# A change to a kernel

A Trainium2 kernel in Tile. Each change is traced through the code before it is run; then its result is given, and at the end why.

## The inputs

From the reference program:

~~~python
kernel_name = 'mk_seq_postln_d2_jaxref_r8_47fc44'
~~~

The reference program's inputs, by name, type and shape:

~~~text
L0_attn_hidden_states: float32 [4, 256, 256]
L0_attn_Wq: float32 [3072, 256]
L0_attn_Wk: float32 [3072, 256]
L0_attn_Wv: float32 [2048, 256]
L0_attn_Wo: float32 [256, 2048]
L0_ffn_W1: float32 [1024, 256]
L0_ffn_W2: float32 [256, 1024]
L0_ffn_W3: float32 [1024, 256]
L1_attn_norm1_w: float32 [256]
L1_attn_wq: float32 [256, 128]
L1_attn_wk: float32 [256, 128]
L1_attn_wv: float32 [256, 256]
L1_attn_w_ig: float32 [256, 8]
L1_attn_b_ig: float32 [8]
L1_attn_w_fg: float32 [256, 8]
L1_attn_b_fg: float32 [8]
L1_attn_w_og: float32 [256, 256]
L1_attn_mh_w: float32 [256]
L1_attn_w_out: float32 [256, 256]
L1_attn_norm2_w: float32 [256]
L1_attn_w_gate: float32 [256, 1024]
L1_attn_w_up: float32 [256, 1024]
L1_attn_w_down: float32 [1024, 256]
L1_ffn_w_gate: int8 [256, 1024]
L1_ffn_w_up: int8 [256, 1024]
L1_ffn_w_down: int8 [1024, 256]
L1_ffn_s_gate: float32 [1024]
L1_ffn_s_up: float32 [1024]
L1_ffn_s_down: float32 [256]
~~~

## The kernel

This version passes the check below. Parts that the changes do not touch are left out, as marked.

~~~python
import contextlib
import itertools
import math
from contextlib import ExitStack
import concourse.bass as bass
import concourse.tile as tile
from concourse import mybir
from concourse._compat import with_exitstack
F32 = mybir.dt.float32
I32 = mybir.dt.int32
F32R = mybir.dt.float32r
AF = mybir.ActivationFunctionType
ALU = mybir.AluOpType
AX = mybir.AxisListType
P = 128
B, S, D = 4, 256, 256
NT = B * S
NJ = NT // P
KC = D // P
H0, DN, DR = 16, 128, 64
NPAIR = H0 // 2
FF = 1024
NH = FF // P
HALF = NT // 2
NJH = HALF // P
H1, DQK, DV1 = 8, 16, 32
HG = H1 // 2
CAP = 15.0
LN_EPS = 1e-5
RMS_EPS = 1e-6
NEG = -1e30
RSQRT_MAGIC = float(0x5F3759DF)
SWAP = [i ^ 1 for i in range(32)]
@with_exitstack
def tile_two_layers(ctx: ExitStack, tc: tile.TileContext, a: dict, out: bass.AP):
    nc = tc.nc
    const = ctx.enter_context(tc.tile_pool(name="const", bufs=1))
    small = ctx.enter_context(tc.tile_pool(name="small", bufs=3))
    psum = ctx.enter_context(tc.tile_pool(name="psum", bufs=2, space=bass.MemoryType.PSUM))
    def bank(tag):
        return psum.tile([P, 512], F32, tag=tag, name=f"ps_{tag}")
    def rsqrt(v, n, scale, eps):
        ve = small.tile([P, n], F32, tag="rs_v", name="rs_v")
        nc.vector.tensor_scalar(ve, v, scale, eps, ALU.mult, ALU.add)
        sh = small.tile([P, n], I32, tag="rs_sh", name="rs_sh")
        nc.vector.tensor_single_scalar(sh, ve.bitcast(I32), 1, ALU.logical_shift_right)
        y = small.tile([P, n], F32, tag="rs_y", name="rs_y")
        nc.vector.tensor_scalar(y.bitcast(I32), sh, -1.0, RSQRT_MAGIC, ALU.mult, ALU.add)
        nc.vector.tensor_scalar_mul(ve, ve, -0.5)
        t = small.tile([P, n], F32, tag="rs_t", name="rs_t")
# ... lines 51 to 54 left out
        return y
    def mm_k(ps, lhs, rhs, n):
        for i in range(n):
            last = nc.tensor.matmul(ps, lhsT=lhs(i), rhs=rhs(i), start=(i == 0), stop=(i == n - 1))
        return last
    wts = tc.alloc_tile_pool(name="wts", bufs=1, side="right")
    attn = tc.alloc_tile_pool(name="attn", bufs=2)
    xT = attn.tile([P, KC, NT], F32, tag="xT", name="xT", bufs=1)
    zeros = lambda n: nc.const_aps.tensor(0.0, [P, n])
    ps = bank("pt")
    for _ in range(5):
        nc.tensor.matmul(ps[:, 0:256], lhsT=zeros(P), rhs=zeros(256), start=True, stop=True)
    cst = const.tile([P, 1024], F32, tag="cst", name="cst")
    def load_tables():
        for h in range(2):
            for x in range(2):
                rows = slice(h * DR + x, (h + 1) * DR, 2)
                src = a["cst"][h * DR + x * 32 : h * DR + (x + 1) * 32, 0:512]
                nc.sync.dma_start(cst[rows, 0:512], src)
    def load_pair(p):
        w = attn.tile([P, KC, 3 * 384], F32, tag="w", name="w_qkv", bufs=2)
        if p == 0:
# ... lines 77 to 82 left out
            nc.sync.dma_start(cst[:, 512:1024], a["cst"][:, 640:1152])
        else:
            nc.sync.dma_start(w[:, :, 0:1024], a["w_qkv"][p])
        wr = attn.tile([P, KC, 2, P], F32, tag="wr", name="w_rot")
# ... lines 87 to 93 left out
    def load_output(p):
        wo = attn.tile([P, 2, D], F32, tag="wo", name="w_o")
        nc.sync.dma_start(wo, a["w_o"][p])
        return wo
# ... lines 98 to 100 left out
    nc.sync.dma_start(xT[:, :, HALF:], a["xT"][:, :, HALF:])
    w_os = {0: load_output(0)}
    cos, sin = cst[:, 0:256], cst[:, 256:512]
    had = cst[:, 512:640]
    mask = cst[:, 640:768]
    ident = cst[:, 896:1024]
    acc = [wts.tile([P, NJH, D], F32, tag=f"acc{n}", name=f"acc{n}") for n in range(2)]
    for n in range(2):
        nc.sync.dma_start(acc[n], a["x"][:, n * NJH : (n + 1) * NJH, :])
    weights[1], w_os[1] = load_pair(1), load_output(1)
    def ff_weight(name, engine=nc.sync, dtype=F32):
        tiled = [P, NH, D] if name in ("w2", "w_down", "q_down") else [P, KC, FF]
        t = wts.tile(tiled, dtype, tag="ff", name=name, bufs=7)
        src = a[name]
        engine.dma_start(t, src.bitcast(mybir.dt.int8) if src.dtype == I32 else src)
        return t
    xsum = wts.tile([P, 2, 4, S], F32, tag="ff", name="xsum", bufs=7)
    wsums = [wts.tile([P, 4, 4 * P], F32, tag="ff", name=f"wsum{k}", bufs=7) for k in range(2)]
    w2b = wts.tile([P, NH, D], F32, tag="ff", name="w2b", bufs=7)
    w2, w1, w3 = (ff_weight(k) for k in ("w2", "w1", "w3"))
    QSCALE = 1.0 / math.sqrt(DN)
    RSCALE = 1.0 / math.sqrt(DR)
    rotated = {}
    QB, XB = P // 32, S // 32
    nothing = lambda: None
    def projections(h):
        p, n = divmod(h, 2)
        w, wr = weights[p]
        qn = attn.tile([P, 2, HALF], F32, tag="qn", name="qn")
        kn = attn.tile([P, 2, HALF], F32, tag="kn", name="kn")
        qr = attn.tile([P, HALF], F32, tag="qr", name="qr")
        kr = attn.tile([P, HALF], F32, tag="kr", name="kr")
        v = attn.tile([P, NJH, 2 * P], F32, tag="v", name="v")
        def product(wcols):
            ps = bank("mm")
            mm_k(ps, wcols, lambda i: xT[:, i, n * HALF : (n + 1) * HALF], KC)
            return ps
        def rope(k, scale, dst):
            ps = product(lambda i: wr[:, i, k, :])
            raw = attn.tile([P, HALF], F32, tag="raw", name="rope_raw", bufs=3)
            nc.scalar.mul(raw, ps, scale)
            swp = attn.tile([P, HALF], F32, tag="swp", name="rope_swp", bufs=3)
            nc.vector.stream_shuffle(swp, raw, SWAP)
            by_b = lambda t: t.rearrange("p (b s) -> p b s", s=S)
            cs, sn = (t.unsqueeze(1).to_broadcast([P, 2, S]) for t in (cos, sin))
            nc.gpsimd.tensor_tensor(by_b(raw), by_b(raw), cs, ALU.mult)
            nc.gpsimd.tensor_tensor(by_b(swp), by_b(swp), sn, ALU.mult)
            rotated[h] = nc.gpsimd.tensor_tensor(dst, raw, swp, ALU.add)
        def nope_q2():
            ps = [bank("mm") for _ in range(2)]
            for i in range(KC):
                for e in range(2):
                    nc.tensor.matmul(
                        ps[e], lhsT=w[:, i, e * P : (e + 1) * P], rhs=xT[:, i, n * HALF : (n + 1) * HALF],
                        start=(i == 0), stop=(i == KC - 1),
                    )
            for e in range(2):
                nc.scalar.mul(qn[:, e, :], ps[e], QSCALE)
        def nope_q(e):
            ps = product(lambda i: w[:, i, e * P : (e + 1) * P])
            return nc.scalar.mul(qn[:, e, :], ps, QSCALE)
        def nope_k(e):
            ps = product(lambda i: w[:, i, 384 + e * P : 384 + (e + 1) * P])
            return nc.scalar.copy(kn[:, e, :], ps)
        def values(jj):
            ps = bank("mm")
            for t in range(2):
                j = n * NJH + 2 * jj + t
                mm_k(
                    ps[:, t * 256 : (t + 1) * 256],
                    lambda i: xT[:, i, j * P : (j + 1) * P],
                    lambda i: w[:, i, 768:1024],
                    KC,
                )
            return nc.vector.tensor_copy(
                v[:, 2 * jj : 2 * jj + 2, :], ps.rearrange("p (t d) -> p t d", t=2)
            )
        units = [lambda: rope(0, RSCALE, qr), lambda: rope(1, 1.0, kr)]
        units += [lambda e=e: nope_q(e) for e in range(2)] if h else [nope_q2, nothing]
        units += [lambda e=e: nope_k(e) for e in range(2)]
        units += [lambda jj=jj: values(jj) for jj in range(2)]
        return (qn, kn, qr, kr, v), units
    def input_sums(n):
        tok = lambda b: slice((2 * n + b) * S, (2 * n + b + 1) * S)
        one, two, three, four = (xsum[:, n, m, :] for m in range(4))
        nc.vector.tensor_tensor(one, xT[:, 0, tok(1)], xT[:, 0, tok(0)], ALU.subtract)
        nc.vector.tensor_tensor(two, xT[:, 1, tok(1)], one, ALU.subtract)
        nc.vector.tensor_tensor(three, xT[:, 1, tok(1)], xT[:, 0, tok(1)], ALU.subtract)
        return nc.vector.tensor_tensor(four, xT[:, 1, tok(0)], two, ALU.subtract)
    def weight_sums(p):
        w, wr = weights[p]
        sums = wsums[p % 2]
        plain = lambda i, c: w[:, i, :].rearrange("p (g c x) -> p g c x", g=3, c=3)[:, :, c, :]
        rot = lambda i, c: wr[:, i, c, :]
        for at, three in (
            (lambda m: sums[:, m, 0:384].rearrange("p (g x) -> p g x", g=3), plain),
            (lambda m: sums[:, m, 384:512], rot),
        ):
            nc.vector.tensor_tensor(at(0), three(0, 1), three(1, 1), ALU.add)
            nc.vector.tensor_tensor(at(1), at(0), three(0, 0), ALU.subtract)
            nc.vector.tensor_tensor(at(2), three(0, 0), three(0, 1), ALU.subtract)
            nc.vector.tensor_tensor(at(3), three(1, 0), at(1), ALU.subtract)
    def fast_projections(h):
        p, n = divmod(h, 2)
        w, wr = weights[p]
        qn = attn.tile([P, 2, HALF], F32, tag="qn", name="qn")
        kn = attn.tile([P, 2, HALF], F32, tag="kn", name="kn")
        qr = attn.tile([P, HALF], F32, tag="qr", name="qr")
        kr = attn.tile([P, HALF], F32, tag="kr", name="kr")
        v = attn.tile([P, NJH, 2 * P], F32, tag="v", name="v")
        batch = lambda b: slice(b * S, (b + 1) * S)
        raw = []
        def rotary(c, b):
            if not raw:
                raw.extend(attn.tile([P, HALF], F32, tag="raw", name="rope_raw", bufs=3) for _ in range(2))
            return raw[c][:, batch(b)]
        def turn(c):
            swp = attn.tile([P, HALF], F32, tag="swp", name="rope_swp", bufs=3)
            with tc.issue_after(settled["softmax"].ins):
                nc.vector.stream_shuffle(swp, raw[c], SWAP)
            by_b = lambda t: t.rearrange("p (b s) -> p b s", s=S)
            cs, sn = (t.unsqueeze(1).to_broadcast([P, 2, S]) for t in (cos, sin))
            nc.gpsimd.tensor_tensor(by_b(raw[c]), by_b(raw[c]), cs, ALU.mult)
            nc.gpsimd.tensor_tensor(by_b(swp), by_b(swp), sn, ALU.mult)
            rotated[h] = nc.gpsimd.tensor_tensor((qr, kr)[c], raw[c], swp, ALU.add)
        def group(which):
            at = (0, 384, 768, None)[which]
            if which == 3:
                block = lambda c, i: wr[:, i, c, :]
            else:
                block = lambda c, i: w[:, i, at + c * P : at + (c + 1) * P]
            dst = (
                lambda c, b: qn[:, c, batch(b)],
# ... lines 234 to 239 left out
        def factors(g, m):
            which, block = g[0], g[1]
            tok = lambda i, b: xT[:, i, (2 * n + b) * S : (2 * n + b + 1) * S]
            s = lambda k: wsums[p % 2][:, k - 1, which * P : (which + 1) * P]
            t = lambda k: xsum[:, n, k - 1, :]
            return {
                1: lambda: (block(0, 0), tok(0, 0)),
                2: lambda: (block(0, 1), tok(1, 0)),
                3: lambda: (s(4), tok(1, 1)),
                4: lambda: (block(1, 1), t(4)),
                5: lambda: (s(1), t(1)),
                6: lambda: (s(2), t(2)),
                7: lambda: (s(3), t(3)),
            }[m]()
        def pair_of_groups(tag, which):
            groups = [group(x) for x in which]
            found = {}
            def products(name, m, start):
                if start and name not in found:
                    found[name] = bank(tag)
                ps = found[name]
                for k, g in enumerate(groups):
                    wt, x = factors(g, m)
                    if g[0] == 2:
                        for j in range(2):
                            nc.tensor.matmul(
                                ps[:, k * S + j * P : k * S + (j + 1) * P],
                                lhsT=x[:, j * P : (j + 1) * P], rhs=wt,
                                start=(start and not k and not j), stop=True, skip_group_check=True,
                            )
                    else:
                        nc.tensor.matmul(
                            ps[:, k * S : (k + 1) * S], lhsT=wt, rhs=x,
                            start=(start and not k), stop=True, skip_group_check=True,
                        )
            def seen(name, k, g):
                ps = found[name][:, k * S : (k + 1) * S]
                return ps.rearrange("p (j d) -> p j d", j=2) if g[0] == 2 else ps
            def copy(c, b):
                for k, g in enumerate(groups):
                    scale = g[3][c]
                    if scale == 1.0:
                        last = nc.scalar.copy(g[2](c, b), seen("x", k, g))
                    else:
                        last = nc.scalar.mul(g[2](c, b), seen("x", k, g), scale)
                return last
            def add(c, b):
                for k, g in enumerate(groups):
                    scale, to = g[3][c], g[2](c, b)
                    if scale == 1.0:
                        last = nc.vector.tensor_tensor(to, seen("y", k, g), to, ALU.add)
                    else:
                        last = nc.vector.scalar_tensor_tensor(
                            to, seen("y", k, g), scale, to, ALU.mult, ALU.add
                        )
                return last
            def first():
                products("x", 1, True)
                return copy(0, 0)
            def second():
                products("y", 2, True)
                return add(0, 0)
            def sixth():
                products("x", 6, False)
                return copy(1, 0)
            def seventh():
                products("y", 7, True)
            def fifth():
                products("x", 5, False)
                last = copy(1, 1)
                add(1, 1)
                return last
            def third():
                products("x", 3, False)
                last = copy(0, 1)
                if 3 in which:
                    turn(0)
                return last
            def fourth():
                products("y", 4, False)
                add(1, 0)
                if 3 in which:
                    turn(1)
# ... lines 323 to 326 left out
    def scores(t, batches):
        qn, kn, qr, kr, _ = t
        ps = {bb: [bank(("sc", "pt")[bb]) for _ in range(2)] for bb in batches}
        queries = lambda bb, qt: slice(bb * S + qt * P, bb * S + (qt + 1) * P)
        keys = lambda bb: slice(bb * S, (bb + 1) * S)
        for bb in batches:
            for e in range(2):
                for qt in range(2):
                    nc.tensor.matmul(
                        ps[bb][e][:, qt * S : (qt + 1) * S],
                        lhsT=qn[:, e, queries(bb, qt)], rhs=kn[:, e, keys(bb)],
                        start=(qt == 0), stop=False, skip_group_check=True,
                    )
        for bb in batches:
            for qt in range(2):
                for e in range(2):
                    rows = slice(e * DR, (e + 1) * DR)
                    nc.tensor.matmul(
                        ps[bb][e][:, qt * S : (qt + 1) * S],
                        lhsT=qr[rows, queries(bb, qt)], rhs=kr[rows, keys(bb)],
                        start=False, stop=(qt == 1), skip_group_check=True,
                    )
        return ps
    def maxima(ps):
        nmax = small.tile([P, 2], F32, tag="nmax", name="nmax", bufs=5)
        nc.vector.tensor_reduce(
            nmax, ps.rearrange("p (t k) -> p t k", t=2), AX.X, ALU.max, negate=True
        )
        return nmax
    def exponentials(ps, nmax):
        pr = attn.tile([P, 2, S], F32, tag="pr", name="pr", bufs=5)
        rsum = small.tile([P, 2], F32, tag="rsum", name="rsum", bufs=5)
        for qt in range(2):
            nc.scalar.activation(
                pr[:, qt, :], ps[:, qt * S : (qt + 1) * S], AF.Exp,
                bias=nmax[:, qt : qt + 1], accum_out=rsum[:, qt : qt + 1],
            )
        return pr, rsum
    def normalized(pr, rsum):
        rinv = small.tile([P, 2], F32, tag="rinv", name="rinv")
        nc.vector.reciprocal(rinv, rsum)
        for qt in range(2):
            nc.vector.tensor_scalar(
                pr[:, qt, :], pr[:, qt, :], rinv[:, qt : qt + 1], None, ALU.mult
            )
        return pr
    def block_transposed(pr, e, cross):
        return nc.vector.transpose(cross[:, :, e], pr.rearrange("p t (x i) -> p x t i", i=32))
    def spread(cross):
        prT = attn.tile([P, 2, 2, QB, 2, 2, 32], F32, tag="prT", name="prT")
        for c in range(QB):
            for r in range(QB):
                nc.sync.dma_start(
                    prT[32 * r : 32 * r + 32, :, :, c],
                    cross[32 * c : 32 * c + 32, :, r : XB : QB],
                )
        return {
            bb: [lambda kt, bb=bb, e=e: prT[:, bb, kt, :, e].rearrange("p c t q -> p t c q") for e in range(2)]
            for bb in range(2)
        }
    def crossing():
        return attn.tile([P, 2, XB, 2, 2, 32], F32, tag="cross", name="cross")
    def transposed_probs(pr):
        ps = bank("pt")
        for kt in range(2):
            for qt in range(2):
                nc.tensor.transpose(
                    ps[:, kt * S + qt * P : kt * S + (qt + 1) * P],
                    pr[:, qt, kt * P : (kt + 1) * P],
                    ident,
                )
        prT = attn.tile([P, 2, S], F32, tag="raw", name="prT_pe", bufs=3)
        nc.scalar.copy(prT, ps.rearrange("p (t q) -> p t q", t=2))
        return lambda kt: prT[:, kt, :]
    def weighted(t, bb, e, probs, po):
        mm_k(
            po[:, e * S : (e + 1) * S],
            lambda i: t[4][:, 2 * bb + i, e * P : (e + 1) * P],
            probs,
            2,
        )
    def output_product(h, bb, po):
        oT = attn.tile([P, 2, S], F32, tag="oT", name="oT")
        nc.scalar.copy(oT, po.rearrange("p (e s) -> p e s", e=2))
        p, n = divmod(h, 2)
        def halves():
            ps = bank("mm")
            for t in range(2):
                mm_k(
                    ps[:, t * D : (t + 1) * D],
                    lambda i: oT[:, i, t * P : (t + 1) * P],
                    lambda i: w_os[p][:, i, :],
                    2,
                )
                if not t:
                    yield
            rows = acc[n][:, 2 * bb : 2 * bb + 2, :]
            yield nc.vector.tensor_tensor(rows, ps.rearrange("p (t d) -> p t d", t=2), rows, ALU.add)
        steps = halves()
        return lambda: next(steps, None)
    settled = {}
    behind = lambda ins: tc.issue_after(ins.ins)
    def first_block(t, units):
        u = iter(units)
        unit = lambda: next(u, nothing)()
        ps = scores(t, (0, 1))
        crossed = crossing()
        def finish(bb, e, found):
            return block_transposed(normalized(*found), e, crossed[:, bb])
        top = [maxima(ps[0][e]) for e in range(2)]
        for e in range(2):
            done = finish(0, e, exponentials(ps[0][e], top[e]))
            evicted = unit()
        with behind(done):
            top = [maxima(ps[1][e]) for e in range(2)]
        with behind(evicted):
            found = [exponentials(ps[1][e], top[e]) for e in range(2)]
        unit()
        unit()
        for e in range(2):
            done = finish(1, e, found[e])
        with behind(done):
            for n in range(2):
                settled["block"] = input_sums(n)
        return spread(crossed)
    ORDER = "A1 A2 V00 A6 V01 A7 A5 B1 B2 A3 A4 B6 B7 V10 B5 V11 O0 B3 O0 B4 O1 O1".split()
    ORDER1 = "A1 A2 B1 B2 A6 A7 B6 B7 A5 B5 V00 A3 V01 A4 B3 B4 V10 V11 O0 O0 O1 O1".split()
    def fast_block(h, t, probs, prev, steps):
        ps = scores(t, (0, 1))
        crossed = crossing()
        po, outs, last = {}, {}, {}
        top = [maxima(ps[bb][e]) for bb in range(2) for e in range(2)]
        found = [exponentials(ps[0][0], top[0])]
        def finish(k):
            bb, e = divmod(k, 2)
            return block_transposed(normalized(*found[k]), e, crossed[:, bb])
        finish(0)
        for step in ORDER1 if h == 1 else ORDER:
            if step[0] == "V":
                bb, e = int(step[1]), int(step[2])
                if not e:
                    po[bb] = bank("ot")
                weighted(prev, bb, e, probs[bb][e], po[bb])
                if e:
                    outs[bb] = output_product(h - 1, bb, po[bb])
            elif step[0] == "O":
                settled["block"] = outs[int(step[1])]()
            else:
                last[step] = steps[step]()
            if step == "A1":
                found.append(exponentials(ps[0][1], top[1]))
            elif step == "A2":
                with behind(last["A2"]):
                    finish(1)
                with behind(last["A1"]):
                    found.append(exponentials(ps[1][0], top[2]))
            elif step == "A6":
                with behind(last["A6"]):
                    found.append(exponentials(ps[1][1], top[3]))
            elif step == "A7":
                finish(2)
            if step in ("A5", "B2") and "A5" in last and "B2" in last:
                with behind(last["B2"]):
                    settled["softmax"] = finish(3)
                out = spread(crossed)
        return out
    NB = 2 * NPAIR
    tiles, units = projections(0)
    after_it, more = projections(1)
    for u in units[2:6] + units[0:2] + units[6:] + more[0:4]:
        u()
    units = more[4:]
    probs, prev = None, None
    for h in range(NB - 1):
        for p in range(1, NPAIR):
            if h == max(1, 2 * p - 2):
                with tc.issue_after(settled["block"].ins):
                    weight_sums(p)
        probs = fast_block(h, tiles, probs, prev, units) if h else first_block(tiles, units)
        if h % 2 == 0:
            if 0 < h < NB - 2:
                w_os[h // 2 + 1] = load_output(h // 2 + 1)
            if h // 2 + 2 < NPAIR:
                weights[h // 2 + 2] = load_pair(h // 2 + 2)
        prev, tiles = tiles, after_it
        if h + 2 < NB:
            after_it, units = fast_projections(h + 2)
    ps = {}
    prs = {}
    rest = []
    for bb in range(2):
        ps.update(scores(tiles, (bb,)))
        top = [maxima(ps[bb][e]) for e in range(2)]
        prs[bb] = [normalized(*exponentials(ps[bb][e], top[e])) for e in range(2)]
        po = bank("ot")
        for e in range(2):
            weighted(prev, bb, e, probs[bb][e], po)
        rest.append(output_product(NB - 2, bb, po))
    for f in rest:
        f()
        f()
    src, dst = w2, w2b
    with tc.issue_after(rotated[6].ins):
        for h in (1, 2, 4):
            pairs = [(c, c + h) for c in range(NH) if not c & h]
            for lo, hi in pairs:
                nc.gpsimd.tensor_tensor(dst[:, lo, :], src[:, lo, :], src[:, hi, :], ALU.add)
# ... lines 534 to 536 left out
    for c in range(NH // 2):
        ps = bank("sc")
        nc.tensor.matmul(
            ps, lhsT=had, rhs=src[:, 2 * c : 2 * c + 2, :].rearrange("p c d -> p (c d)"),
            start=True, stop=True,
        )
        nc.scalar.mul(
# ... lines 544 to 547 left out
    for bb in range(2):
        po = bank("ot")
        for e, got in enumerate([transposed_probs(pr) for pr in prs[bb]]):
            weighted(tiles, bb, e, got, po)
        rest.append(output_product(NB - 1, bb, po))
    for f in rest:
        f()
        f()
    attn.release()
    late = ctx.enter_context(tc.tile_pool(name="late", bufs=1))
    work = ctx.enter_context(tc.tile_pool(name="work", bufs=2))
    mix = tc.alloc_tile_pool(name="mix", bufs=1, side="right")
    dram = ctx.enter_context(tc.tile_pool(name="dram", bufs=1, space=bass.MemoryType.DRAM))
    halves = range(2)
    turns = {"d": itertools.cycle(("mm", "sc")), "m": itertools.cycle(("pt", "ot"))}
    def bank(tag):
        return psum.tile([P, 512], F32, tag=next(turns[tag]), name=f"ps_{tag}")
    def load(name, shape):
        t = late.tile(list(shape), F32, tag=name, name=name)
        nc.sync.dma_start(t, a[name])
        return t
    w_if = late.tile([P, KC, 64], F32, tag="w_if", name="w_if")
    nc.gpsimd.memset(w_if, 0.0)
    nc.sync.dma_start(w_if[:, :, 0:40], a["w_if"])
    b_if = late.tile([P, 1], F32, tag="b_if", name="b_if")
    nc.gpsimd.memset(b_if, 0.0)
    for bb in range(2):
# ... lines 575 to 579 left out
    w_qk = late.tile([P, KC, 2, P], F32, tag="w_qk", name="w_qk")
# ... lines 581 to 589 left out
    s_down = late.tile([P, D], F32, tag="s_down", name="s_down")
    nc.sync.dma_start(s_down, a["s_down"].partition_broadcast(P))
    xb = [work.tile([P, NJH, D], F32, tag=f"xb{n}", name=f"xb{n}", bufs=1) for n in halves]
    xs = [work.tile([P, NJH, D], F32, tag=f"xs{n}", name=f"xs{n}", bufs=1) for n in halves]
    hos = xs
    def feature_major(n):
        return work.tile([P, KC, HALF], F32, tag="fm", name=f"fm{n}")
    def hidden(n, pool):
        return pool.tile([P, NH, HALF], F32, tag="hT", name=f"hT{n}")
    def statistics(rows, mv):
        st = small.tile([P, 6], F32, tag="ln_st", name="ln_st")
        nc.vector.bn_stats(st, rows)
        nc.vector.bn_aggr(mv, st)
    def layernorm(src, dst, nj=NJH):
        mv = small.tile([P, nj, 2], F32, tag="ln_mv", name="ln_mv")
        for j in range(nj):
            statistics(src[:, j, :], mv[:, j, :])
        rstd = rsqrt(mv[:, :, 1], nj, 1.0, LN_EPS)
        for j in range(nj):
            nc.vector.tensor_scalar(
                dst[:, j, :], src[:, j, :], mv[:, j, 0:1], rstd[:, j : j + 1],
                ALU.subtract, ALU.mult,
            )
    def rmsnorm(src, dst):
        ss = small.tile([P, NJH], F32, tag="rms_ss", name="rms_ss")
        for j in range(NJH):
            junk = work.tile([P, D], F32, tag="junk", name="junk")
            nc.scalar.activation(junk, src[:, j, :], AF.Square, accum_out=ss[:, j : j + 1])
        rstd = rsqrt(ss, NJH, 1.0 / D, RMS_EPS)
        for j in range(NJH):
            nc.vector.tensor_scalar(
                dst[:, j, :], src[:, j, :], rstd[:, j : j + 1], None, ALU.mult
            )
    def transposed(src, dst, tag, weight=None):
        for c in range(KC):
            pt = bank(tag)
            for j in range(NJH):
                nc.tensor.transpose(
                    pt[:, j * P : (j + 1) * P], src[:, j, c * P : (c + 1) * P], ident
                )
            if weight is None:
                evicted = nc.scalar.copy(dst[:, c, :], pt)
            else:
                evicted = nc.vector.tensor_scalar(dst[:, c, :], pt, weight[:, c : c + 1], None, ALU.mult)
        return evicted
    evictions = []
    chained = []
    def glu(xT, wg, wu, hT, tag):
        for c in range(NH):
            cols = slice(c * P, (c + 1) * P)
            pg, pu = bank(tag), bank(tag)
            mm_k(pg, lambda i: wg[:, i, cols], lambda i: xT[:, i, :], KC)
            yield 1.7
            mm_k(pu, lambda i: wu[:, i, cols], lambda i: xT[:, i, :], KC)
            g = work.tile([P, HALF], F32, tag="glu_g", name="glu_g")
            evictions.append(nc.scalar.activation(g, pg, AF.Tanh, scale=0.5))
            nc.vector.scalar_tensor_tensor(g, g, 1.0, pg, ALU.add, ALU.mult)
            nc.vector.tensor_tensor(hT[:, c, :], pu, g, ALU.mult)
            yield 1.7
    def down(hT, wd, j, tag, rows):
        po = bank(tag)[:, :D]
        for i in range(NH):
            nc.tensor.matmul(
                po, lhsT=hT[:, i, j * P : (j + 1) * P], rhs=wd[:, i, :], start=(i == 0), stop=(i == NH - 1)
            )
            if i == NH // 2 - 1:
                yield 1.7
        with tc.issue_after(chained[-1].ins) if chained else contextlib.nullcontext():
            nc.vector.scalar_tensor_tensor(rows, po, 0.5, rows, ALU.mult, ALU.add)
        yield 1.7
    def ffn0(n, tag):
        fm, hT = feature_major(n), hidden(n, hid)
        layernorm(acc[n], acc[n])
        yield 0.0
        transposed(acc[n], fm, tag)
        yield 0.9
        yield from glu(fm, w1, w3, hT, tag)
        for j in range(NJH):
            yield from down(hT, w2h, j, tag, acc[n][:, j, :])
        layernorm(acc[n], xb[n])
    def ffn1(n, tag):
        h2 = work.tile([P, NJH, D], F32, tag="hin", name=f"h2_{n}")
# ... lines 672 to 674 left out
        evicted = transposed(h2, fm, tag, vecs[:, 4:6])
        with tc.issue_after(evicted.ins):
            for j in range(NJH):
                nc.vector.tensor_tensor(xs[n][:, j, :], acc[n][:, j, :], xb[n][:, j, :], ALU.add)
        yield 0.9
        yield from glu(fm, w_gate, w_up, hT, tag)
        for j in range(NJH):
            yield from down(hT, w_down, j, tag, xs[n][:, j, :])
            if j % 2:
                layernorm(xs[n][:, j - 1 : j + 1], xb[n][:, j - 1 : j + 1], 2)
    ones = mix.tile([2 * 32, S], F32, tag="ones", name="ones")
    nc.gpsimd.memset(ones, 1.0)
    bias = mix.tile([P, 1], F32, tag="bias", name="bias")
    nc.scalar.mul(bias, b_if, 1.0 / CAP)
    DV = DV1 + 1
    HV = H1 * DV
    own = mix.tile([P, H1], F32, tag="own", name="own")
    nc.vector.tensor_reduce(own, ident.rearrange("p (h d) -> p h d", h=H1), AX.X, ALU.add)
    pick = mix.tile([P, 2], F32, tag="pick", name="pick")
    nc.vector.tensor_reduce(pick, own.rearrange("p (g two) -> p two g", two=2), AX.X, ALU.add)
    def mlstm_in(n, t):
        hin = work.tile([P, NJH, D], F32, tag="hin", name=f"hin{n}")
# ... lines 697 to 702 left out
        for i in range(KC):
            for g in range(2):
                for bb in range(2):
                    at = 64 * g + 32 * bb
                    gated = nc.tensor.matmul(
                        pg[at : at + 32, 0:S], lhsT=w_if[:, i, 32 * g : 32 * g + 32],
                        rhs=fm[:, i, bb * S : (bb + 1) * S], start=(i == 0), stop=(i == KC - 1),
                        skip_group_check=True,
                    )
        gt = mix.tile([P, S], F32, tag="gt", name="gt")
        nc.scalar.activation(gt, pg[:, 0:S], AF.Tanh, bias=bias, scale=1.0 / CAP)
        gates(n, t, gt)
        for bb in range(2):
            distances(t, bb)
        yield 0.0
        pq, pk = bank("m"), bank("m")
        with tc.issue_after(gated.ins):
            mm_k(pq, lambda i: w_qk[:, i, 0, :], lambda i: fm[:, i, :], KC)
            mm_k(pk, lambda i: w_qk[:, i, 1, :], lambda i: fm[:, i, :], KC)
        qT = mix.tile([P, HALF], F32, tag="qT", name=f"qT{n}")
        nc.scalar.mul(qT, pq, 1.0 / math.sqrt(DQK))
        kT = mix.tile([P, 2, HALF], F32, tag="kT", name=f"kT{n}")
        for odd in range(2):
            nc.vector.tensor_scalar(kT[:, odd, :], pk, pick[:, odd : odd + 1], None, ALU.mult)
        va = mix.tile([P, NJH, H1, DV], F32, tag="va", name=f"va{n}")
        nc.gpsimd.memset(va[:, :, :, DV1], 1.0)
        sig = mix.tile([P, NJH, D], F32, tag="sig", name=f"sig{n}")
        t.update(va=va, sig=sig, qT=qT, kT=kT)
        for j in range(NJH):
            if j == NJH - 1:
                by_token(n, t)
                keys_by_token(n, t, fm)
            pv = bank("m")
            mm_k(pv, lambda i: fm[:, i, j * P : (j + 1) * P], lambda i: w_vo[:, i, :], KC)
            nc.scalar.copy(va[:, j, :, 0:DV1], pv[:, 0:D].rearrange("p (h d) -> p h d", h=H1))
            nc.scalar.activation(sig[:, j, :], pv[:, D:], AF.Tanh, scale=0.5)
        decays(t, 0, 0)
    def keys_by_token(n, t, fm):
        pt = bank("m")
        for bb in range(2):
            mm_k(
                pt[:, bb * P : (bb + 1) * P],
                lambda i: fm[:, i, bb * S : bb * S + P],
# ... lines 746 to 748 left out
        ks = mix.tile([P, 2, H1, DQK], F32, tag="ks", name=f"ks{n}")
        for bb in range(2):
# ... lines 751 to 756 left out
    def gates(n, t, gt):
        rows = mix.tile([64, 3, S], F32, tag="rows", name="rows")
        g, em, fac = rows[:, 0, :], rows[:, 1, :], rows[:, 2, :]
        lsp = mix.tile([64, S], F32, tag="lsp", name="lsp")
        fcum = mix.tile([64, S], F32, tag="fcum", name="fcum")
        gmax = mix.tile([64, S], F32, tag="gmax", name="gmax")
        neg = mix.tile([64, 1], F32, tag="neg", name="neg", bufs=2)
# ... lines 764 to 768 left out
        far = dram.tile([2, H1, S], F32, tag=f"far{n}", name=f"far{n}")
        for bb in range(2):
            nc.sync.dma_start(far[bb], gmax[32 * bb : 32 * bb + H1, :])
        t["far"] = far
        last = gmax[:, P - 1 : P]
        nc.vector.tensor_scalar_mul(neg, last, -1.0)
        nc.vector.tensor_tensor(lsp, fcum, gmax, ALU.add)
        nc.scalar.activation(fac[:, 0:P], g[:, 0:P], AF.Exp, bias=neg)
        nc.scalar.activation(fac[:, P:S], gmax[:, P:S], AF.Exp, bias=last, scale=-1.0)
        nc.scalar.activation(em, lsp, AF.Exp, scale=-1.0)
        t["rows"] = rows
    def by_token(n, t):
        pt = bank("m")
        for c in range(2):
            for k in range(3):
                at = (3 * c + k) * 64
                nc.tensor.transpose(
                    pt[:, at : at + 64], t["rows"][:, k, c * P : (c + 1) * P], ident[:64, :64]
                )
        tok = mix.tile([P, 2, 3, 64], F32, tag="tok", name=f"tok{n}")
        nc.vector.tensor_copy(tok, pt[:, 0:384].rearrange("p (c k r) -> p c k r", c=2, k=3))
        t["tok"] = tok
    def between(t, bb):
        ps = bank("m")
        nc.tensor.matmul(
            ps[:, :HV], lhsT=t["ks"][:, bb].rearrange("p h d -> p (h d)"),
            rhs=t["va"][:, 2 * bb].rearrange("p h d -> p (h d)"), start=True, stop=True,
        )
        state = mix.tile([P, HV], F32, tag="state", name="state", bufs=2)
# ... lines 798 to 802 left out
        po = bank("m")
        second = slice(bb * S + P, (bb + 1) * S)
        nc.tensor.matmul(po[:, :HV], lhsT=t["qT"][:, second], rhs=state, start=True, stop=True)
        part = mix.tile([P, H1, DV], F32, tag="part", name="part", bufs=2)
        scale = t["tok"][:, 1, 2, 32 * bb : 32 * bb + H1]
# ... lines 808 to 813 left out
    def distances(t, bb):
        ex = mix.tile([P, H1, 2, P], F32, tag="ex", name="ex", bufs=2)
# ... lines 816 to 826 left out
    def decays(t, bb, half):
        ex = t["ex", bb]
        with tc.issue_after(evictions[-1].ins):
            for h in range(half * HG, (half + 1) * HG):
                for c in range(2):
                    at = 32 * bb + h
                    nc.scalar.activation(
                        ex[:, h, c, :], ex[:, h, c, :], AF.Exp, bias=t["tok"][:, c, 0, at : at + 1]
                    )
    def within(t, bb):
        ps = [bank("m") for _ in range(HG)]
        for odd in range(2):
            for c in range(2):
                for r in range(HG):
                    rows = slice(32 * r, 32 * r + 32)
                    tok = slice(bb * S + c * P, bb * S + (c + 1) * P)
                    nc.tensor.matmul(
                        ps[r][:, (2 * odd + c) * P : (2 * odd + c + 1) * P],
                        lhsT=t["kT"][rows, odd, tok], rhs=t["qT"][rows, tok],
                        start=True, stop=True,
                    )
        for r in range(HG):
# ... lines 849 to 852 left out
    def attend(t, bb, half, hv):
        ph = bank("m")
        for c in range(2):
            for x in range(HG):
                nc.tensor.matmul(
                    ph[:, (c * HG + x) * DV : (c * HG + x + 1) * DV],
                    lhsT=t["ex", bb][:, half * HG + x, c, :], rhs=t["va"][:, 2 * bb + c, half * HG + x, :],
                    start=True, stop=True,
                )
        heads = slice(half * HG, (half + 1) * HG)
# ... lines 863 to 866 left out
    def head_norm(n, t, bb, hv):
        den = small.tile([P, 2, H1], F32, tag="den", name="den")
# ... lines 869 to 872 left out
        hh = mix.tile([P, 2, H1, DV1], F32, tag="hh", name="hh", bufs=2)
# ... lines 874 to 878 left out
        ms = small.tile([P, 2 * H1], F32, tag="ms", name="ms")
# ... lines 880 to 888 left out
    def run(stream):
        for _ in stream:
            pass
    def take(count, stream):
        return itertools.islice(stream, count)
    def mlstm(n):
# ... lines 895 to 897 left out
        for k, _ in enumerate(zip(*carried)):
            yield 1.7
            if not k:
                decays(t, 0, 1)
        for bb in range(2):
            hv = mix.tile([P, 2, H1, DV], F32, tag="hv", name="hv", bufs=2)
            within(t, bb)
            if not bb:
                decays(t, 1, 0)
            yield 3.4
            for half in range(2):
                attend(t, bb, half, hv)
            if not bb:
                decays(t, 1, 1)
                yield 1.7
            chained.append(head_norm(n, t, bb, hv))
        yield 9.0
        fm = feature_major(n)
        transposed(hos[n], fm, "m", vecs[:, 2:4])
        yield 1.7
        for j in range(NJH):
            po = bank("m")[:, :D]
            mm_k(po, lambda i: fm[:, i, j * P : (j + 1) * P], lambda i: w_out[:, i, :], KC)
            nc.vector.tensor_tensor(acc[n][:, j, :], po, xb[n][:, j, :], ALU.add)
    def rest(engine, v, hi, lo):
        engine.tensor_tensor(lo, v, hi.bitcast(F32), ALU.subtract)
    def mm_parts(ps, terms):
        for k, (lhs, rhs) in enumerate(terms):
            nc.tensor.matmul(ps, lhsT=lhs, rhs=rhs, start=(k == 0), stop=(k == len(terms) - 1))
    out_v = out.rearrange("b (t p) d -> p b t d", p=P)
    def rows_of(t, b):
        return t[b // 2][:, 2 * (b % 2) : 2 * (b % 2) + 2, :]
    def ffn2_in(n):
        x = split.tile([P, 2, KC, HALF], F32R, tag="qx", name="qx")
        for c in range(KC):
            pt = bank("d")
            for j in range(NJH):
                nc.tensor.transpose(
                    pt[:, j * P : (j + 1) * P], xb[n][:, j, c * P : (c + 1) * P], ident
                )
            nc.scalar.copy(x[:, 0, c], pt)
            rest(nc.vector, pt, x[:, 0, c], x[:, 1, c])
        return x
    rooted = []
    def ffn2_up(x, hT, last=False):
        for c in range(NH):
# ... lines 944 to 947 left out
            g = split.tile([P, HALF], F32, tag="gq", name="gq", bufs=4)
# ... lines 949 to 952 left out
            copied = nc.scalar.copy(hT[:, 0, c, :], g)
            rest(nc.vector if c % 2 or last and c >= NH // 2 else nc.gpsimd, g, hT[:, 0, c, :], hT[:, 1, c, :])
            if last and c == NH - 1:
                with tc.issue_after(copied.ins):
                    rooted.append(
                        nc.scalar.activation(small.tile([P, 1], F32, tag="junk1", name="junk1"), eps, AF.Sqrt)
                    )
            yield 1.8
    def ffn2_sums(b, hT):
        po = [bank("m")[:, :D] for _ in range(2)]
        at = b % 2 * S
        for j, blocks in ((0, range(0, NH - 1)), (1, range(0, NH // 2)), (0, (NH - 1,)), (1, range(NH // 2, NH))):
            for i in blocks:
                for k in range(2):
                    nc.tensor.matmul(
                        po[j], lhsT=hT[:, k, i, at + j * P : at + (j + 1) * P], rhs=q_down[:, i, :],
                        start=(i == 0 and k == 0), stop=(i == NH - 1 and k == 1),
                    )
        return po
    def ffn2_rows(b, po):
        xd, xe = rows_of(xb, b), rows_of(xs, b)
        mv = small.tile([P, 2, 2], F32, tag="out_mv", name="out_mv", bufs=3)
        for j in range(2):
            nc.vector.tensor_tensor(xe[:, j, :], po[j], s_down, ALU.mult)
            nc.vector.tensor_tensor(xe[:, j, :], xe[:, j, :], xd[:, j, :], ALU.add)
            statistics(xe[:, j, :], mv[:, j, :])
        return xe, mv
    eps = late.tile([P, 1], F32, tag="eps", name="eps")
    nc.gpsimd.memset(eps, LN_EPS)
    def root_rsqrt(v):
        root = small.tile([P, 2], F32, tag="rs_v", name="root")
        with tc.issue_after(rooted[0].ins):
            nc.scalar.activation(root, v, AF.Sqrt, bias=eps)
        ve = small.tile([P, 2], F32, tag="rs_sh", name="ve")
        nc.vector.tensor_scalar(ve, v, LN_EPS, -0.5, ALU.add, ALU.mult)
        y = small.tile([P, 2], F32, tag="rs_y", name="rstd")
        nc.vector.reciprocal(y, root)
        t = small.tile([P, 2], F32, tag="rs_t", name="rs_t")
# ... lines 991 to 994 left out
    def ffn2_down(b, po, end=False):
        xe, mv = ffn2_rows(b, po)
        rstd = root_rsqrt(mv[:, :, 1])
        shift = small.tile([P, 1], F32, tag="shift", name="shift")
        nc.vector.scalar_tensor_tensor(shift, mv[:, 0, 0:1], -1.0, rstd[:, 0:1], ALU.mult, ALU.mult)
        for j in (1, 0):
            if not j:
                nc.scalar.activation(xe[:, j, :], xe[:, j, :], AF.Identity, bias=shift, scale=rstd[:, j : j + 1])
            else:
                nc.vector.tensor_scalar(
                    xe[:, j, :], xe[:, j, :], mv[:, j, 0:1], rstd[:, j : j + 1], ALU.subtract, ALU.mult
                )
            if end:
                (nc.sync if j else nc.scalar).dma_start(out_v[:, b, j : j + 1], xe[:, j : j + 1])
        if not end:
            nc.sync.dma_start(out_v[:, b], xe)
    def merge(first, other):
        owed = 0.0
        for wait in first:
            owed += wait
            while owed > 0:
                took = next(other, None)
                if took is None:
                    break
                owed -= took
    def after(wait, stream):
        yield wait
        for _ in stream:
            yield 0.0
    def chain(*streams):
        for s in streams:
            yield from s
    hid = tc.alloc_tile_pool(name="hid", bufs=2)
# ... lines 1028 to 1041 left out
    split = tc.alloc_tile_pool(name="split", bufs=2, side="right")
    hts = [split.tile([P, 2, NH, HALF], F32R, tag="qh", name="qh0", bufs=1)]
    one = ffn1(1, "m")
    merge(chain(take(1, one), [6.0]), left)
    run(left)
    run(take(1 + 2 * NH + 2 * NJH - 3, one))
    x = ffn2_in(0)
    run(one)
    hid.release()
    end = tc.alloc_tile_pool(name="end", bufs=1)
    hts.append(end.tile([P, 2, NH, HALF], F32R, tag="qh1", name="qh1"))
# ... lines 1053 to 1055 left out
    run(first)
    second = ffn2_up(x, hts[1], last=True)
    run(take(4, second))
    po = ffn2_sums(0, hts[0])
# ... lines 1060 to 1066 left out
def _chunks(a):
    import numpy as np
    return np.ascontiguousarray(a.reshape(-1, P, a.shape[1]).transpose(1, 0, 2))
# ... lines 1070 to 1087 left out
def _layout(i):
    import numpy as np
    x = i["L0_attn_hidden_states"].reshape(NT, D)
    wq, wk, wv, wo = (i[f"L0_attn_W{c}"] for c in "qkvo")
    n0 = H0 * DN
    pairs = []
    for p in range(NPAIR):
        plain, rot = slice(p * 2 * DN, (p + 1) * 2 * DN), slice(n0 + p * 2 * DR, n0 + (p + 1) * 2 * DR)
        pairs.append(_chunks(np.concatenate([wq[plain], wq[rot], wk[plain], wk[rot], wv[plain]]).T))
    g = lambda k: i[f"L1_attn_{k}"]
    heads = np.zeros((2, D, H1, 32), np.float32)
# ... lines 1099 to 1130 left out
def kernel(**inputs):
# ... lines 1132 to 1137 left out
    for name, v in laid.items():
        v = np.ascontiguousarray(v)
        arrays[f"in_{name}"] = v
        aps[name] = nc.dram_tensor(f"in_{name}", v.shape, mybir.dt.from_np(v.dtype), kind="ExternalInput").ap()
    out = nc.dram_tensor("out", (B, S, D), F32, kind="ExternalOutput").ap()
    with tile.TileContext(nc) as tc:
        tile_two_layers(tc, aps, out)
    r = run_bass_kernel_spmd(nc, [arrays], core_ids=[0])
    return r.results[0]["out"]
~~~

## The check

Each version is built for the chip and then run in the instruction-level simulator with its race detector on. The run must end, and the outputs must be finite and agree with the reference within bounds. A version can fail by a data race, a semaphore race, a deadlock, NaN or inf, wrong values, a read of memory that it has not written, or a refusal by the build. The simulator fills memory that was never written with NaN and refuses most reads of bytes that still belong to an earlier tile. Tile gives a tile its slot at its first write; tiles of one tag take their slots in the order in which the code first writes them, while other ready work may be reordered; a deadlock over slots is found when the kernel is built.

## Change 1, to the kernel above

~~~diff
--- before.py
+++ after.py
@@ -180,6 +180,10 @@
         units += [lambda e=e: nope_k(e) for e in range(2)]
         units += [lambda jj=jj: values(jj) for jj in range(2)]
         return (qn, kn, qr, kr, v), units
+    turn_of = []
+    def in_turn(emit):
+        with tc.issue_after(turn_of[-1].ins) if turn_of else contextlib.nullcontext():
+            turn_of.append(emit())
     def input_sums(n):
         tok = lambda b: slice((2 * n + b) * S, (2 * n + b + 1) * S)
         one, two, three, four = (xsum[:, n, m, :] for m in range(4))
@@ -262,15 +266,19 @@
                     wt, x = factors(g, m)
                     if g[0] == 2:
                         for j in range(2):
-                            nc.tensor.matmul(
-                                ps[:, k * S + j * P : k * S + (j + 1) * P],
-                                lhsT=x[:, j * P : (j + 1) * P], rhs=wt,
-                                start=(start and not k and not j), stop=True, skip_group_check=True,
+                            in_turn(
+                                lambda: nc.tensor.matmul(
+                                    ps[:, k * S + j * P : k * S + (j + 1) * P],
+                                    lhsT=x[:, j * P : (j + 1) * P], rhs=wt,
+                                    start=(start and not k and not j), stop=True, skip_group_check=True,
+                                )
                             )
                     else:
-                        nc.tensor.matmul(
-                            ps[:, k * S : (k + 1) * S], lhsT=wt, rhs=x,
-                            start=(start and not k), stop=True, skip_group_check=True,
+                        in_turn(
+                            lambda: nc.tensor.matmul(
+                                ps[:, k * S : (k + 1) * S], lhsT=wt, rhs=x,
+                                start=(start and not k), stop=True, skip_group_check=True,
+                            )
                         )
             def seen(name, k, g):
                 ps = found[name][:, k * S : (k + 1) * S]
@@ -399,11 +407,13 @@
         nc.scalar.copy(prT, ps.rearrange("p (t q) -> p t q", t=2))
         return lambda kt: prT[:, kt, :]
     def weighted(t, bb, e, probs, po):
-        mm_k(
-            po[:, e * S : (e + 1) * S],
-            lambda i: t[4][:, 2 * bb + i, e * P : (e + 1) * P],
-            probs,
-            2,
+        in_turn(
+            lambda: mm_k(
+                po[:, e * S : (e + 1) * S],
+                lambda i: t[4][:, 2 * bb + i, e * P : (e + 1) * P],
+                probs,
+                2,
+            )
         )
     def output_product(h, bb, po):
         oT = attn.tile([P, 2, S], F32, tag="oT", name="oT")
@@ -412,11 +422,13 @@
         def halves():
             ps = bank("mm")
             for t in range(2):
-                mm_k(
-                    ps[:, t * D : (t + 1) * D],
-                    lambda i: oT[:, i, t * P : (t + 1) * P],
-                    lambda i: w_os[p][:, i, :],
-                    2,
+                in_turn(
+                    lambda: mm_k(
+                        ps[:, t * D : (t + 1) * D],
+                        lambda i: oT[:, i, t * P : (t + 1) * P],
+                        lambda i: w_os[p][:, i, :],
+                        2,
+                    )
                 )
                 if not t:
                     yield
~~~

### Trace

1. The diff, hunk by hunk.
- Hunk 1 adds the Python list `turn_of` and the helper `in_turn(emit)`. It runs `emit()` under `tc.issue_after(turn_of[-1].ins)` and appends the result. No tile, tag or semaphore.
- Hunk 2 wraps the matmuls of `products` in `in_turn`. Same `ps` slices, operands and flags; the banks are `found["x"]` and `found["y"]` of `bank(tag)`.
- Hunk 3 wraps the `mm_k` of `weighted`, which writes `po` of tag "ot" and reads `v` and `prT`.
- Hunk 4 wraps the `mm_k` in `halves` of `output_product`, which writes a bank of tag "mm" and reads `oT` and `w_os[p]`.

2. What the helper adds. `issue_after` puts an order-only edge from each instruction traced in the block to the named instruction, on that instruction's engine. Every wrapped instruction is a matmul, so the edges are TensorE to TensorE. `turn_of[-1]` is always an instruction traced earlier, so every new edge points backward in trace order. On the first call the list is empty and `nullcontext()` is taken; `contextlib` is imported at the top.

3. Does `emit()` return an object with `.ins`? In hunk 2 it returns the result of `nc.tensor.matmul`, and `gated.ins` in `mlstm_in` is the same attribute on such a result. In hunks 3 and 4 `mm_k` ends with `return last`, the last matmul. Both matmuls of an `mm_k` follow the previous entry, and the second accumulates on the columns of the first. The build has a valid target each time.

4. Do the lambdas capture stale loop variables? `in_turn` calls `emit()` at once, before `k`, `j`, `wt`, `x` or `t` move on. In `halves`, `t` = 0 is emitted, then `yield`; `t` = 1 is emitted at the next `next`. Columns 0:256 and 256:512 are written as before. Arguments are unchanged character for character.

5. The flags in `products`. For bank "x", `first` has `start` true: only k = 0 (and j = 0) sets the start flag, and k = 1 writes columns 256:512 without it. The Trainium skill, "PSUM — Partial Sum Buffer", states that a start matmul clears the written-bits of the whole bank, and later groups on disjoint columns then overwrite. That needs k = 0 ahead of k = 1. The chain puts each product behind the one traced before it, which is exactly that order. The Trainium skill, "TensorE: Matmul & The Clock Gate", states that matmuls start and end in program order. `sixth`, `fifth` and `third` then accumulate in trace order, each after the `copy` that reads the previous partial sum, by data dependencies that the diff leaves alone.

6. The flags in `weighted` and `halves`. e = 0 writes `po[:, 0:256]` with start on i = 0 and stop on i = 1. e = 1 starts again in the same bank, which clears the bits of the first group. If e = 1's start fell between e = 0's two matmuls, the sum would be lost. With the chain, both matmuls of e = 1 follow `turn_of[-1]`, which is e = 0's last matmul or something chained behind it (A6 between V00 and V01 in `ORDER`). The same holds for t = 0 and t = 1 of the output product. The order is tighter than before.

7. Can the new edges close a cycle with data dependencies? Those also point backward in trace order, as do the existing `behind(...)` and `issue_after` edges. A cycle can then only come through a slot: a first write that needs a release whose readers sit behind it. That is traced per tag, with PSUM at `bufs=2` for "mm", "sc", "pt", "ot". Lines 323 to 326, which give each pair of groups its tag, are left out.

8. PSUM slots in `fast_block`, h = 2 as a middle trip. `scores(t, (0, 1))` takes two "sc" and two "pt" banks. They are released after `maxima` and `exponentials`. The last exponentials are traced after A6, `with behind(last["A6"])`, and depend on A6's copy, hence on A1, A2, V00, A6 in the chain. Pair A and B each take two banks. A's first writes come at A1 and A2; B's at B1 and B2, after every exponential has been traced. The "ot" banks are first written at V00 and V10, each released by `nc.scalar.copy(oT, po...)` traced straight after V01 and V11.

9. The "mm" tag in the same trip. `halves` calls `bank("mm")` lazily at the first O0, after A3 and A4, the last steps of pair A. The first O1 takes another after B4. O0's bank is freed by the `tensor_tensor` into `acc` at the second O0. Whichever tag A holds, its readers `copy` and `add` are all traced by A4, before O0's first write; B's readers end at B4, before O1's. With B on "mm" alongside O0 three tiles would be live in two slots and third and fourth of B would follow. In `ORDER1` (h = 1), A1 A2 B1 B2 come first, and all four exponentials are traced by A6. B1 precedes A6 in trace, so it is the place where a chain could bite if B's tag were "sc" or "pt".

10. Following step 9: in `ORDER1`, if B shared "pt" with `ps[1]`, B2 would need the slot freed by the exponentials of `ps[1][1]`, which sit behind A6's copy, while the chain now puts A6 behind B2. That would be a cycle. In `ORDER1` V00, the first `bank("ot")`, is moved after B5, and V01 and V10 precede B's end, so "ot" for B would also hold three live tiles. The tag is in unprinted lines. For h = 1 the steps are `units`: before the loop `units = more[4:]`, then at the end of h = 0 `fast_projections(2)` replaces it. The printed lines therefore do not show the cycle. If B takes "sc", B1 needs `ps[0][0]` freed (exponentials traced first) and B2 needs `ps[0][1]` freed (traced after A1); both precede B1 in trace, and no cycle forms in either order.

11. SBUF slots. `oT`, `qn`, `kn`, `v` have two slots; `raw` and `swp` three. `after_it` is assigned after `prev, tiles = tiles, after_it`, so in block h the steps fill h + 1's tiles, while `prev` is h − 1 and `tiles` is h. `v` of h + 1 needs the slot of h − 1, read until V11. Its first write is an ACT `copy`, at B1 or A1 in trace, ahead of V10 and V11 in the chain if nothing delays them. `copy(0, 0)` for the values group then waits on V11, while `sixth` accumulates after that copy and is chained ahead of V11 (B6 before V10 in `ORDER`; A6 before V01).

12. Checking step 11. `v` is allocated as `attn.tile([P, NJH, 2 * P], F32, tag="v", name="v")` in a pool with `bufs=2`. In block h = 1: `prev` is v(0), `t` is v(1), needed in block 2, and the steps write v(2). Three tiles, two slots. v(2)'s first write waits for the release of v(0), which needs V00 to V11 of block 1. Before the change the scheduler could issue those V steps early, as ready work. Now V00 is chained behind B5 in `ORDER1`. B5 and A5 follow B6 and A6, which accumulate into bank "x" only after `copy(0, 0)` has read it. For the values group that copy writes `dst(0, 0)`, part of v(2). Values sit in pair A or B, and the first and sixth steps of both stand before V00. The cycle: copy into v(2) waits on V11, V11 on B5, B5 on the sixth product, the sixth on that copy.

13. Weighing. Operands, flags and data are unchanged, so no race or wrong value arises. The `dst` lines for values are unprinted, but `v` is the only values tile returned and `seen` shapes that group for it. The slot cycle on tag "v" at h = 1 follows from printed counts and holds on every schedule. The forecast is a deadlock, found at build.

Verdict before the run: it deadlocks (chance of passing: 10 in 100).

### Result

The version deadlocked.

~~~text
DeadlockException: Deadlock detected!
Tile w_o_726 (needed by I-727, InstDMACopy from kernel.py::96) is waiting for a slot of tag 'wo' of pool 'attn' (bufs=2); all of that tag's slots are held by w_o_111, w_o_98.
Tile v_330 (needed by I-407, InstTensorCopy from kernel.py::290) is waiting for a slot of tag 'v' (without tag= or offset=, a tile's tag is its name) of pool 'attn' (bufs=2); all of that tag's slots are held by v_127, v_132.
Tile ps_sc_539 (needed by I-543, InstMatmult from kernel.py::343) is waiting for a slot of tag 'sc' of pool 'psum' (bufs=2); all of that tag's slots are held by ps_sc_402, ps_sc_408.
Tile w_qkv_728 (needed by I-729, InstDMACopy from kernel.py::85) is waiting for a slot of tag 'w' of pool 'attn' (bufs=2); all of that tag's slots are held by w_qkv_104, w_qkv_319.
If the tiles on a line above must be live at the same time, raise bufs= for their tag or give some of them another tag.
  line 1155, in kernel: with tile.TileContext(nc) as tc:
~~~

## Trying a fix

Step 12 found the cycle: v_330 is v(2), whose copy I-407 needs a slot held by v_127 and v_132, v(0) and v(1). The chained V steps come after B1. The sc, w and wo waits follow. ORDER has this slip too; V11 must precede B1 in both lists.

~~~diff
--- before.py
+++ after.py
@@ -462,6 +462,6 @@
                 settled["block"] = input_sums(n)
         return spread(crossed)
-    ORDER = "A1 A2 V00 A6 V01 A7 A5 B1 B2 A3 A4 B6 B7 V10 B5 V11 O0 B3 O0 B4 O1 O1".split()
-    ORDER1 = "A1 A2 B1 B2 A6 A7 B6 B7 A5 B5 V00 A3 V01 A4 B3 B4 V10 V11 O0 O0 O1 O1".split()
+    ORDER = "A1 A2 V00 A6 V01 A7 A5 V10 V11 B1 B2 A3 A4 B6 B7 B5 O0 B3 O0 B4 O1 O1".split()
+    ORDER1 = "A1 A2 V00 V01 V10 V11 B1 B2 A6 A7 B6 B7 A5 B5 A3 A4 B3 B4 O0 O0 O1 O1".split()
     def fast_block(h, t, probs, prev, steps):
         ps = scores(t, (0, 1))
~~~

Every read of v(h - 1) now stands before the first write of v(h + 1) in the chain, so the two slots suffice and no tile grows. The steps of pairs A and B keep their relative order. The numbers 402, 407 and 408 place the values group in pair B on sc. The remaining risk is pair A's tag, likely mm: with ot, the chained V steps would wait for a bank that A3 and A4 still need. Chance of passing: 87 in 100.

The patched version passed the check.

The run confirms that the new lists build and pass with the chain intact; it was not run on a chip. The patch cures the fault, giving up the V steps among pair B's products. Neither list was tested alone. "V11 must precede B1 in both lists" is stricter than the cycle asks: the copy traced at B1 waits for V11, but the first chained product that waits for that copy is B6, so for the "v" slots V11 has to precede B6. This holds with two "v" slots and values in pair B; that placement, which the forecast takes from the message's numbers, rests on left-out lines.

## Why change 1 failed

A tile gets its slot at its first write, so that write has to wait until the last reader of the tile before it in the slot is done. The rule comes from the check and from `bufs=2` on the pool `attn`. If that reader is ordered behind work that needs the new tile's first write, no order satisfies both.

The same `v` lines stand in the passing kernel. There `weighted` had no edge to `products`, so its matmuls could be issued early and free the slot.

On a chip. The build stops while the instructions are being ordered, so no program exists and nothing reaches a chip.

The trace in hindsight. Step 12 decided it, with the right cause.

Step 10 is false in "V01 and V10 precede B's end". In `ORDER1` V10 follows B4; V00 and V01 precede it.

Steps 9 and 10 rested on left-out tags, steps 12 and 13 on the left-out `dst` lines for values. The message settles the latter: `copy` is the first writer of `v_330`. It reports no wait on "pt", "ot" or "mm". The patched version keeps the chain and still has B1 and B2 ahead of A6 in `ORDER1`, so the "pt" cycle suspected in step 10 is absent there. The ids suggest that the values pair holds "sc".

To carry over. When order-only edges chain one engine's instructions in trace order, count for each tag the tiles that are live in trace order against `bufs`. A higher count marks a place to look, not yet a deadlock. A tag that fitted only because the readers of an old tile could be issued early deadlocks once those readers are chained behind work that depends on the new tile's first write.
